# A change to a kernel

A Trainium2 kernel in raw Bass. Each change is traced through the code before it is run; then its result is given, and at the end why.

## The inputs

From the reference program:

~~~python
kernel_name = 'mk_gnn_resnorm_d1_gnn_r32_bd027d'
_drawn_inputs = setup_inputs
def setup_inputs(seed: int=0):
    np.random.seed(seed)
    _w = jnp.asarray
    def _rec_inputs():
        import jax
        import jax.numpy as jnp
        _gk = jax.random.key(seed)
        x = -0.000202 + 1 * jax.random.normal(jax.random.fold_in(_gk, 1), (50000, 128), jnp.float32)
        _s = jax.random.randint(jax.random.fold_in(_gk, 2), (12500,), 0, 50000, jnp.int32)
        _d = jax.random.randint(jax.random.fold_in(_gk, 3), (12500,), 0, 50000, jnp.int32)
        _loop = jnp.arange(50000, dtype=jnp.int32)
        src = jnp.concatenate([_s, _d, _loop])
        dst = jnp.concatenate([_d, _s, _loop])
        _o = jnp.argsort(dst, stable=True)
        src = src[_o]
        dst = dst[_o]
        return (x, src, dst)
    x, src, dst = _rec_inputs()
    def _L0_gnn_setup():
        import jax, jax.numpy as jnp
        import numpy as np
        NUM_LAYERS = 4
        HIDDEN = 128
        N_NODES = 50000
        N_EDGES = 25000
        def _gru_cell(inp, h, w_ih, w_hh, b_ih, b_hh):
            gi = inp @ w_ih.T + b_ih
            gh = h @ w_hh.T + b_hh
            i_r, i_z, i_n = jnp.split(gi, 3, axis=-1)
            h_r, h_z, h_n = jnp.split(gh, 3, axis=-1)
            r = jax.nn.sigmoid(i_r + h_r)
            z = jax.nn.sigmoid(i_z + h_z)
            n = jnp.tanh(i_n + r * h_n)
            return (1.0 - z) * n + z * h
        key = jax.random.key(seed)
        ks = jax.random.split(key, 8)
        s = 1.0 / np.sqrt(HIDDEN)
        node_embed = jax.random.normal(ks[0], (N_NODES, HIDDEN), dtype=jnp.float32)
        edge_index = jax.random.randint(ks[1], (2, N_EDGES), 0, N_NODES, dtype=jnp.int64)
        weight = jax.random.normal(ks[2], (NUM_LAYERS, HIDDEN, HIDDEN), dtype=jnp.float32) * s
        w_ih = jax.random.normal(ks[3], (3 * HIDDEN, HIDDEN), dtype=jnp.float32) * s
        w_hh = jax.random.normal(ks[4], (3 * HIDDEN, HIDDEN), dtype=jnp.float32) * s
        b_ih = jax.random.normal(ks[5], (3 * HIDDEN,), dtype=jnp.float32) * s
        b_hh = jax.random.normal(ks[6], (3 * HIDDEN,), dtype=jnp.float32) * s
        return {'node_embed': node_embed, 'edge_index': edge_index, 'weight': weight, 'w_ih': w_ih, 'w_hh': w_hh, 'b_ih': b_ih, 'b_hh': b_hh}
    _L0_gnn_all = _L0_gnn_setup()
    _L0_gnn_in = {k: v for k, v in _L0_gnn_all.items() if k in ('weight', 'w_ih', 'w_hh', 'b_ih', 'b_hh')}
    del _L0_gnn_all
    return {'x': x, 'src': src, 'dst': dst, 'L0_gnn_weight': _L0_gnn_in['weight'], 'L0_gnn_w_ih': _L0_gnn_in['w_ih'], 'L0_gnn_w_hh': _L0_gnn_in['w_hh'], 'L0_gnn_b_ih': _L0_gnn_in['b_ih'], 'L0_gnn_b_hh': _L0_gnn_in['b_hh']}
def setup_inputs(seed=0):
    import zlib
    import numpy as np
    out = dict(_drawn_inputs(seed))
    spreads = {}
    factors = {}
    for name, (base, spread) in spreads.items():
        noise = np.random.default_rng([zlib.crc32(name.encode()), seed]).standard_normal(out[name].shape)
        drawn = base * np.exp(spread * noise) if base else spread * noise
        out[name] = jnp.asarray(drawn.astype(out[name].dtype))
    for name, factor in factors.items():
        out[name] = (out[name] * factor).astype(out[name].dtype)
    return out
~~~

## The kernel

This version passes the check below. Parts that the changes do not touch are left out, as marked.

~~~python
from contextlib import ExitStack
import concourse.bass as bass
from concourse import mybir
F32 = mybir.dt.float32
F32R = mybir.dt.float32r
I32 = mybir.dt.int32
U8 = mybir.dt.uint8
ALU = mybir.AluOpType
ACT = mybir.ActivationFunctionType
P = 128
BANK = 512
D = 128
ROWS = 125
SIXTEENTHS = 112
RPP = 4
BLK = ROWS * RPP
CP = ROWS + 1
COLS = RPP * CP
# ... lines 19 to 25 left out
HALF = COLS // 2
RING = 5
UNROLL = 10
# ... lines 29 to 38 left out
ROWLAG = 2
OUTLAG = 9
PRE = 3
# ... lines 42 to 51 left out
def build(nc, x, src, dst, weight, w_ih, w_hh, b_ih, b_hh, out):
    N = x.shape[0]
    E = src.shape[0]
    L = weight.shape[0]
    NB = N // BLK
    GROUPS = NB // UNROLL
    TURNS = NB // RING
# ... lines 59 to 72 left out
    with ctx:
# ... lines 74 to 77 left out
        def sem(name):
            return ctx.enter_context(nc.semaphore(name))
        ident = sb("ident", [P, P])
# ... lines 81 to 90 left out
        bih = sb("bih", [P, 3])
        bhh = sb("bhh", [P, 3])
        bsum = sb("bsum", [P, 3])
# ... lines 94 to 130 left out
        before = sb("before", [CHUNK, CHUNK])
# ... lines 132 to 147 left out
        hT = sb("hT", [P, RING, COLS])
        h_hi = sb("h_hi", [P, RING, COLS], F32R)
        h_lo = sb("h_lo", [P, RING, COLS], F32R)
# ... lines 151 to 153 left out
        rg = sb("rg", [P, COLS])
        zg = sb("zg", [P, COLS])
        narg = sb("narg", [P, COLS])
        diff = sb("diff", [P, COLS])
        newT = sb("newT", [P, RING, COLS])
        o_rows = sb("o_rows", [ROWS, RING, RPP * D])
        x_rows = sb("x_rows", [ROWS, RING, RPP * D])
        y_rows = sb("y_rows", [ROWS, UNROLL, RPP * D])
        new_flat = newT[:, :, :].rearrange("p r n -> p (r n)")
# ... lines 163 to 168 left out
        bn = sb("bn", [ROWS, UNROLL, RPP, 6])
        mv = sb("mv", [ROWS, UNROLL, RPP, 4])
        veps = sb("veps", [ROWS, UNROLL, RPP])
        rstd = sb("rstd", [ROWS, UNROLL, RPP])
        nmr = sb("nmr", [ROWS, UNROLL, RPP])
        mhalf = sb("mhalf", [ROWS, RING, RPP])
        pH = ps("pH", BANK)
        pA = ps("pA", 2 * BANK)
        pR = ps("pR", BANK)
        pZ = ps("pZ", BANK)
        pHN = ps("pHN", BANK)
        pIN = ps("pIN", BANK)
        pO = ps("pO", BANK)
        sums_of = pA[:, 0:COLS]
        sel_at = [RPP * sum(hi - lo for lo, hi in SPANS[:j]) for j in range(TILES + 1)]
        def bank_of_rows(l, u):
            return (pO, pH)[u % 2 if l == L - 1 else 0]
        def n_bank(u):
            return (pIN[:, 0:COLS], pA[:, BANK:BANK + COLS])[u % 2]
        def of_rows(cols, j):
            return cols.rearrange("p (k r) -> p k r", k=RPP)[:, :, SPANS[j][0]:SPANS[j][1]]
        def first_sums(j):
            return of_rows((sums_of, n_bank(1), n_bank(0))[j], j)
        def selection(u, j):
            return sel[:, u % 2, sel_at[j]:sel_at[j + 1]].rearrange("p (k r) -> p k r", k=RPP)
# ... lines 194 to 211 left out
        s_store = [sem(f"rows_stored_{u}") for u in range(RING)]
        s_cstore = [sem(f"columns_stored_{u}") for u in range(RING)]
        s_pH = sem("h_transposed")
        s_hT = sem("h_copied")
        s_hhi = sem("h_high_parts")
        s_hlo = sem("h_low_parts")
        s_hlov = sem("h_low_parts_by_vector")
        s_ghi = sem("gathered_high_parts")
        s_glo = sem("gathered_low_parts")
        s_ahi = sem("agg_high_parts")
        s_alo = sem("agg_low_parts")
        s_ghi0 = sem("first_block_gathered_high_parts")
        s_glo0 = sem("first_block_gathered_low_parts")
        s_pA0 = sem("first_block_edges_summed")
# ... lines 226 to 231 stand in the diff
        s_agg = sem("agg_made")
        s_R = sem("r_product")
        s_Z = sem("z_product")
        s_HN = sem("hn_product")
        s_IN = sem("in_product")
        s_r = sem("r_gate")
        s_z = sem("z_gate")
        s_n = sem("n_gate")
        s_t1 = sem("r_times_hn")
        s_t2 = sem("n_argument")
        s_d = sem("h_minus_n")
        s_e = sem("z_times_difference")
        s_new = sem("new_state")
        s_pO = sem("state_transposed_back")
        s_o = sem("rows_ready")
# ... lines 247 to 267 left out
        def blocks(eng, step):
            for u in range(UNROLL):
                step(0, u, u == 0, False)
            with eng.Fori(1, GROUPS - 1) as i:
                for u in range(UNROLL):
                    step(i, u, False, False)
            for u in range(UNROLL):
                step(GROUPS - 1, u, False, u == UNROLL - 1)
        def after(i, u, k=1):
            i, u = i + (u + k) // UNROLL, (u + k) % UNROLL
            return UNROLL * i + u, u, i
        def on_from(l, i, u, k):
            if exists(i, u, k):
                b, v, j = after(i, u, k)
                return l, b, v, j
            if l < L - 1:
                return l + 1, (u + k) % UNROLL, (u + k) % UNROLL, 0
            return None
        def ends(tile):
# ... lines 287 to 292 stand in the diff
            if u % RING != at % RING:
                return None
            first = u - at
            hi, hu = i + first // UNROLL, first % UNROLL
            if isinstance(hi, int) and hi < 0:
                return None
            return slice(hu, hu + RING), turn(hi, hu)
        def exists(i, u, k):
            return not isinstance(i, int) or UNROLL * i + u + k < NB
        def exists_before(i, u, k):
            return not isinstance(i, int) or UNROLL * i + u >= k
# ... lines 304 to 308 left out
        def _(sp):
# ... lines 310 to 317 left out
            sp.dma_start(bih[:, :], b_ih.rearrange("(c o) -> o c", c=3), allow_slow_non_contiguous=True).then_inc(s_w, 16)
            sp.dma_start(bhh[:, :], b_hh.rearrange("(c o) -> o c", c=3), allow_slow_non_contiguous=True).then_inc(s_w, 16)
# ... lines 320 to 327 left out
            def load_columns(l, b, u):
                sp.dma_start(hT[:, u % RING, :], columns_of(columns[l], b)).then_inc(s_load[u % RING], 16)
            def store_columns(l, b, u):
                sp.wait_ge(s_new, l * NB + b + 1)
                sp.nop(nofuse=True)
                sp.dma_start(columns_of(columns[l + 1], b), newT[:, u % RING, :]).then_inc(s_cstore[u % RING], 16)
            def store(l, b, u, in_place=False):
                sp.wait_ge(s_o, l * NB + b + 1)
                sp.nop(nofuse=True)
                to = out if l == L - 1 else states[l + 1]
                for part in PARTS:
                    rows = y_rows[part, u, :] if in_place else o_rows[part, u % RING, :]
                    sp.dma_start(rows_of(to, b)[part, :], rows).then_inc(s_store[u % RING], 16)
            def fast_path():
                for l in range(L):
# ... lines 343 to 350 left out
                    def step(i, u, first, last):
                        b = UNROLL * i + u
# ... lines 353 to 369 left out
                        if l and exists(i, u, RING):
                            sp.wait_ge(s_d, l * NB + b + 1)
# ... lines 372 to 375 left out
                        if l < L - 1 and not exists(i, u, RING):
                            sp.wait_ge(s_d, l * NB + b + 1)
                            sp.wait_ge(s_cstore[u % RING], 16 * (TURNS * l + 1))
# ... lines 379 to 389 left out
                for u in range(RING):
                    sp.wait_ge(s_store[u], 32 * TURNS * L)
                    sp.wait_ge(s_cstore[u], 16 * TURNS * (L - 1))
            def general_path():
                sp.wait_ge(s_pH, PRE)
                for u in range(RING):
                    sp.wait_ge(s_xld[u], 32)
                for l in range(L):
                    if l:
                        sp.wait_ge(s_store[0], 32 * NB * l)
# ... lines 400 to 413 left out
                    def one(b, first):
                        if not (first and l == 0):
                            sp.wait_ge(s_store[0], 32 * (l * NB + b))
# ... lines 417 to 424 left out
                sp.wait_ge(s_store[0], 32 * NB * L)
# ... lines 426 to 432 left out
        def _(pool):
            nc.gpsimd.memset(dst_i[:, EC:EC + 1], N).then_inc(s_const, 1)
            nc.gpsimd.memset(ones[:, :], 1.0).then_inc(s_const, 1)
            nc.gpsimd.memset(ident[:, :], 0.0).then_inc(s_zero, 1)
# ... lines 437 to 463 left out
            def split_h(l, b, u, behind=None, whole=False, ready=1):
                cols = slice(0, COLS if whole or l == L - 1 else HALF)
                pool.wait_ge(s_hhi, l * NB + b + ready)
                if behind is not None:
                    pool.wait_ge(s_e, behind)
                nc.gpsimd.tensor_tensor(h_lo[:, u % RING, cols], hT[:, u % RING, cols], h_hi[:, u % RING, cols].bitcast(F32),
                                        ALU.subtract).then_inc(s_hlo, 1)
# ... lines 471 to 474 left out
            def gather(l, b, u, t, used):
# ... lines 476 to 480 left out
                else:
                    pool.wait_ge(s_idx[u % RING], 16 * (TURNS * l + t))
# ... lines 483 to 493 left out
            def fast_path():
                for l in range(L):
                    def step(i, u, first, last):
                        b = UNROLL * i + u
                        if first and l:
                            for v in range(RING):
                                pool.wait_ge(s_store[v], 32 * TURNS * l)
# ... lines 501 to 505 left out
                        half = half_done(i, u, RING + ROWLAG + 1) if l == L - 1 else None
# ... lines 507 to 544 left out
        def _(pe):
# ... lines 546 to 560 left out
            for l, bank in enumerate((pZ, pHN, pIN, pH)):
# ... lines 562 to 565 left out
            def turn_h(g, u, loaded, loads, start):
                pe.wait_ge(loaded, 16 * loads)
                at_least(s_hhi, g, start)
                for k in range(RPP):
                    last = nc.tensor.transpose(pH[:, k * CP:k * CP + ROWS], x_rows[:, u % RING, k * D:(k + 1) * D],
                                               ident[0:ROWS, 0:ROWS])
                last.then_inc(s_pH, 1)
            pe.wait_ge(s_v, V_WEIGHTS)
            for c in range(PRE):
                turn_h(c, c, s_xld[c % RING], 2, c == 0)
            pe.wait_ge(s_v, V_SLOTS)
            for j in range(TILES):
                nc.tensor.transpose(pA[:, j * NB:(j + 1) * NB], slot_dl[0:NB, j * P:(j + 1) * P], ident[0:NB, 0:NB])
            for j in range(TILES):
                last = nc.tensor.transpose(pA[:, BANK + j * NB:BANK + (j + 1) * NB],
                                           slot_src[0:NB, j * P:(j + 1) * P], ident[0:NB, 0:NB])
# ... lines 582 to 584 left out
            nc.tensor.matmul(pR[0:1, 0:1], checks[0:EP, :], ones[0:EP, 0:1], start=True, stop=True).then_inc(s_flag, 1)
# ... lines 586 to 612 left out
            def products_on_state(l, b, u, start, halves, ready=1):
                g = l * NB + b
                pe.wait_ge(s_hlo, g + ready)
                if halves:
                    pe.wait_ge(s_hlov, g + 1 - PRE)
                at_least(s_r, g, start)
                product(l, u, pR[:, 0:COLS], 0, ("state",), True, False)
                at_least(s_t1, g, start)
                product(l, u, pHN[:, 0:COLS], 2, ("state",)).then_inc(s_HN, 1)
            def sum_first(l, start):
                at_least(s_alo if l == L - 1 else s_agg, l * NB, start)
                if l == L - 1:
                    pe.wait_ge(s_hlo, l * NB + 1)
                    for j in range(TILES):
                        nc.tensor.matmul(first_sums(j), ident_r[:, :], of_rows(h_hi[:, 0, :], j), start=True, stop=False)
                        nc.tensor.matmul(first_sums(j), ident_r[:, :], of_rows(h_lo[:, 0, :], j), start=False, stop=False)
                pe.wait_ge(s_sel, l * NB + 1)
                for j in range(TILES):
                    pe.wait_ge(*of_first(j, s_ghi0, s_ghi, l))
                    nc.tensor.matmul(first_sums(j), g_hi[:, 0, j, :], selection(0, j), start=l < L - 1, stop=False)
                    pe.wait_ge(*of_first(j, s_glo0, s_glo, l))
                    nc.tensor.matmul(first_sums(j), g_lo[:, 0, j, :], selection(0, j), start=False,
                                     stop=True).then_inc(s_pA if ends(j) else s_pA0, 1)
            def r_on_sums(l, b, u):
                pe.wait_ge(s_alo, l * NB + b + 1)
                product(l, u, pR[:, 0:COLS], 0, ("in",), False, True).then_inc(s_R, 1)
            def n_on_sums(l, b, u, reused):
                if reused is not None:
                    pe.wait_ge(s_new, reused)
                product(l, u, n_bank(u), 2, ("in",)).then_inc(s_IN, 1)
            def z_product(l, b, u, start):
                at_least(s_z, l * NB + b, start)
                product(l, u, pZ[:, 0:COLS], 1, ("in", "state")).then_inc(s_Z, 1)
            def z_on_state(l, b, u, start):
                at_least(s_z, l * NB + b, start)
                product(l, u, pZ[:, 0:COLS], 1, ("state",), True, False)
            def z_on_sums(l, u):
                product(l, u, pZ[:, 0:COLS], 1, ("in",), False, True).then_inc(s_Z, 1)
            def turn_back(l, b, u, start, added=None):
                g = l * NB + b
                pe.wait_ge(s_new, g + 1)
                if l == L - 1:
                    if start:
                        pe.wait_ge(s_o, l * NB)
                    elif added is not None:
                        pe.wait_ge(s_y, added)
                else:
                    at_least(s_o, g, start and l == 0)
                bank = bank_of_rows(l, u)
                for k in range(RPP):
                    last = nc.tensor.transpose(bank[0:ROWS, k * D:(k + 1) * D], newT[:, u % RING, k * CP:k * CP + ROWS],
                                               ident[:, :])
                last.then_inc(s_pO, 1)
            def fast_path():
                for l in range(L):
                    def step(i, u, first, last):
                        b = UNROLL * i + u
                        start = first and l == 0
                        if first:
                            if l == 0:
                                turn_h(PRE, PRE, s_xld[PRE % RING], 2, False)
                        ramp = isinstance(i, int) and i == 0 and u < RAMP
                        products_on_state(l, b, u, start, l < L - 1 and (l > 0 or exists_before(i, u, PRE)))
                        if first:
# ... lines 677 to 684 left out
                        elif not ramp and exists(i, u, 2):
                            sum_edges(l, *after(i, u, 2)[:2], False)
                        if first:
# ... lines 688 to 690 left out
                        if ramp and u != 2:
                            nu = 5 if u == 3 else u + 1
                            sum_edges(l, nu, nu, False)
                        if not first:
                            pb, pu, _ = after(i, u, -1)
                            turn_back(l, pb, pu, isinstance(i, int) and pb == 0,
                                      pb - 1 if exists_before(i, u, 3) else None)
# ... lines 698 to 704 stand in the diff
                for l in range(L):
                    def edge_row(r, first):
                        k = l * NCH + r
                        pe.wait_ge(s_ediag, k + 1)
                        nc.tensor.matmul(pZ[0:CHUNK, 0:CHUNK], ones[0:CHUNK, 0:CHUNK], e_diag[:, :],
                                         start=True, stop=True).then_inc(s_ebc, 1)
                        pe.wait_ge(s_ev, 5 * k + 2)
                        pe.wait_ge(s_ego[l], 2 * 16 * (r + 1))
                        nc.tensor.matmul(pHN[0:CHUNK, 0:D], e_same[:, :], e_rows[:, :],
# ... lines 714 to 717 left out
                    def one(b, first):
                        start = first and l == 0
                        turn_h(PRE + l * NB + b, 0, s_load[0], l * NB + b + 1, False)
# ... lines 721 to 723 left out
                        for k in range(RPP):
                            last = nc.tensor.transpose(pA[:, k * CP:k * CP + ROWS], y_rows[:, 1, k * D:(k + 1) * D],
                                                       ident[0:ROWS, 0:ROWS])
                        last.then_inc(s_pA, 1)
                        products_on_state(l, b, 0, start, False, PRE + 1)
# ... lines 729 to 731 left out
                        turn_back(l, b, 0, first, b)
# ... lines 733 to 740 left out
        def _(act):
            act.wait_ge(s_const, 7)
            nc.scalar.copy(ident_r[:, :], ident[:, :]).then_inc(s_identr, 1)
            act.wait_ge(s_wt, 1)
            nc.scalar.copy(wT[:, :, :].rearrange("p l d -> p (l d)"), pH[:, 0:L * D]).then_inc(s_wtc, 1)
            nc.scalar.copy(wihT[:, :], pO[:, 0:3 * D]).then_inc(s_wtc, 1)
            nc.scalar.copy(whh_hi[:, :], pR[:, 0:3 * D]).then_inc(s_wtc, 1)
            for l, bank in enumerate((pZ, pHN, pIN, pH)):
                act.wait_ge(s_wf, l + 1)
                nc.scalar.copy(wf_hi[:, l, :], bank[:, 0:3 * D]).then_inc(s_wfc, 1)
            def copy_turned(g, u):
                act.wait_ge(s_pH, g + 1)
                nc.scalar.copy(hT[:, u % RING, :], pH[:, 0:COLS]).then_inc(s_hT, 1)
                nc.scalar.copy(h_hi[:, u % RING, :], pH[:, 0:COLS]).then_inc(s_hhi, 1)
            for c in range(PRE):
                copy_turned(c, c)
            def high_h(l, b, u, loads):
                if l == 0:
                    copy_turned(b, u)
                else:
                    act.wait_ge(s_load[u % RING], 16 * loads)
                    nc.scalar.copy(h_hi[:, u % RING, :], hT[:, u % RING, :]).then_inc(s_hhi, 1)
            def high_gathered(l, b, u, t):
                act.wait_ge(s_gath[u % RING], 16 * TILES * (TURNS * l + t + 1 if u % RING else (TURNS - 1) * l + t))
                nc.scalar.copy(g_hi[:, u % 2, :, :].rearrange("p j d -> p (j d)"),
                               gath[:, u % RING, :, :].rearrange("p j d -> p (j d)")).then_inc(s_ghi, 1)
            def widen(l, b, u):
# ... lines 768 to 770 left out
                nc.scalar.copy(sel[:, u % 2, :], sel8[:, bass.ds(b, 1), :].rearrange("p o c -> p (o c)")).then_inc(s_sel, 1)
            def high_part(l, b, u, summed=False):
                act.wait_ge(s_pA if summed else s_agg, l * NB + b + 1)
                nc.scalar.copy(a_hi[:, u % RING, :], sums_of if summed else aggT[:, :]).then_inc(s_ahi, 1)
            def first_gathered(l, j):
                act.wait_ge(s_gath0[j], 16 * (l + 1))
                nc.scalar.copy(g_hi[:, 0, j, :], gath[:, 0, j, :]).then_inc(s_ghi if ends(j) else s_ghi0, 1)
            def first_high_part(l, j):
                act.wait_ge(*of_first(j, *((s_pA0, s_pA) if l == L - 1 else (s_agg0, s_agg)), l))
                nc.scalar.copy(of_rows(a_hi[:, 0, :], j),
                               first_sums(j) if l == L - 1 else of_rows(aggT[:, :], j)).then_inc(s_ahi if ends(j) else s_ahi0, 1)
            def r_gate(l, b, u, start):
                g = l * NB + b
                if not start:
                    act.wait_ge(s_t1, g)
                act.wait_ge(s_R, g + 1)
                nc.scalar.activation(rg[:, :], pR[:, 0:COLS], ACT.Sigmoid, bias=bsum[:, 0:1]).then_inc(s_r, 1)
            def n_gate(l, b, u):
                act.wait_ge(s_t2, l * NB + b + 1)
                nc.scalar.activation(n_bank(u), narg[:, :], ACT.Tanh, bias=bih[:, 2:3]).then_inc(s_n, 1)
# ... lines 791 to 796 stand in the diff
                    act.wait_ge(s_store[u % RING], 32 * stored)
                nc.scalar.copy(o_rows[:, u % RING, :], pO[0:ROWS, 0:RPP * D]).then_inc(s_o, 1)
            def normalise(u, stored, shifted, part):
                if part == 0:
                    act.wait_ge(s_store[u % RING], 32 * stored)
                    act.wait_ge(s_nmr, shifted)
                for k in range(part * RPP // 2, (part + 1) * RPP // 2):
                    last = nc.scalar.activation(o_rows[:, u % RING, k * D:(k + 1) * D], y_rows[:, u, k * D:(k + 1) * D],
                                                ACT.Identity, bias=nmr[:, u, k:k + 1], scale=rstd[:, u, k:k + 1])
                if part:
                    last.then_inc(s_o, 1)
            def normalise_in_place(u, shifted, columns):
                act.wait_ge(s_nmr, shifted)
                for k in range(columns):
                    row = y_rows[:, u, k * D:(k + 1) * D]
                    last = nc.scalar.activation(row, row, ACT.Identity, bias=nmr[:, u, k:k + 1], scale=rstd[:, u, k:k + 1])
                last.then_inc(s_o, 1)
            def fast_path():
                for l in range(L):
                    final = l == L - 1
                    lag = OUTLAG if final else 2
                    def earlier(t):
                        return None if l == 0 and isinstance(t, int) and t == 0 else TURNS * l + t
                    def rows(i, u):
                        if not final and exists_before(i, u, lag):
                            pb, pu, pi = after(i, u, -lag)
                            rows_out(l, pb, pu, earlier(turn(pi, pu)))
                    def normal(i, u, part):
                        if final and exists_before(i, u, lag):
                            pb, pu, pi = after(i, u, -lag)
                            normalise(pu, earlier(turn(pi, pu)), turn(pi, pu) + 1, part)
                    def step(i, u, first, last):
                        b = UNROLL * i + u
                        if first:
                            for c in range(2):
                                widen(l, c, c)
                            first_gathered(l, 0)
                            first_gathered(l, 1)
                            first_high_part(l, 0)
                            first_gathered(l, 2)
                            first_high_part(l, 1)
                            first_high_part(l, 2)
# ... lines 839 to 845 stand in the diff
                            rows(i, u)
                            if u == 3:
                                widen(l, 5, 5)
                        coming = on_from(l, i, u, PRE)
                        if coming:
                            nl, nb, nu, ni = coming
                            high_h(nl, nb, nu, TURNS * (nl - 1) + turn(ni, nu) + 1)
                            if nl == l and not ramp:
                                high_gathered(l, nb, nu, turn(ni, nu))
                                if not final:
                                    widen(l, nb, nu)
                        if ramp and u == 0:
                            high_gathered(l, 1, 1, 0)
                        if ramp and u == 1:
                            widen(l, 3, 3)
                        if ramp and u == 2:
                            widen(l, 4, 4)
# ... lines 863 to 876 stand in the diff
                        if ramp and u == 0:
                            high_part(l, 1, 1, final)
                            widen(l, 2, 2)
                        if ramp and u == 1:
                            high_gathered(l, 3, 3, 0)
                        if ramp and u == 3:
                            high_gathered(l, 6, 6, 1)
                            high_part(l, 5, 5, final)
                            widen(l, 6, 6)
                    blocks(act, step)
                    for k in range(lag, 0, -1):
# ... lines 888 to 895 stand in the diff
                    def one(b, first):
                        copy_turned(PRE + l * NB + b, 0)
                        high_part(l, b, 0)
                        r_gate(l, b, 0, first and l == 0)
                        n_gate(l, b, 0)
                        z_gate(l, b, 0)
                        if l < L - 1:
                            rows_out(l, b, 0, None if first and l == 0 else l * NB + b)
# ... lines 904 to 914 left out
        def _(dve):
# ... lines 916 to 921 left out
            n_ = slice(0, NB)
# ... lines 923 to 928 left out
            done(v.scalar_tensor_tensor(onehot[0:EP, :], start_row[0:EP, :], cand[0:EP, 0:1], beyond[0:EP, :],
                                        ALU.is_gt, ALU.subtract))
# ... lines 931 to 933 left out
            for j in range(TILES):
                last = v.tensor_scalar(tmp_c[n_, j, 0:MF], found[:, j, 0:MF], range_start[n_, j:j + 1], None,
                                       ALU.is_lt, ALU.add, accum_out=stat[n_, 4 + j:5 + j])
            done(last)
            done(v.tensor_tensor(stat[n_, 8:8 + TILES], found[:, :, MF], stat[n_, 4:4 + TILES], ALU.add))
            done(v.tensor_scalar(stat[n_, 12:12 + TILES], stat[n_, 8:8 + TILES], -1.0, 0.0, ALU.add, ALU.max))
# ... lines 940 to 942 left out
            done(v.tensor_tensor(wide_a[0:EP, :], dst_i[0:EP, 1:EC + 1], dst_i[0:EP, 0:EC], ALU.subtract))
            done(v.tensor_tensor(wide_b[0:EP, :], src_i[0:EP, :], dst_i[0:EP, 0:EC], ALU.not_equal))
            done(v.scalar_tensor_tensor(wide_c[0:EP, :], wide_a[0:EP, :], 1.0, wide_b[0:EP, :],
                                        ALU.is_equal, ALU.mult, accum_out=sums[0:EP, 0:1]))
            done(v.tensor_scalar(wide_c[0:EP, :], wide_a[0:EP, :], 0.0, None, ALU.is_equal, ALU.add,
                                 accum_out=sums[0:EP, 1:2]))
            done(v.tensor_scalar(wide_c[0:EP, :], wide_a[0:EP, :], 1.0, None, ALU.is_equal, ALU.add,
# ... lines 950 to 952 left out
            for j in range(TILES):
                last = v.tensor_scalar(tmp_a[n_, j, :], win_dst[n_, j, 0:WIN], range_start[n_, j:j + 1], None, ALU.subtract)
            done(last)
            done(v.scalar_tensor_tensor(tmp_c[n_, :, :], tmp_a[n_, :, :], 0.0, tmp_b[n_, :, :], ALU.is_ge, ALU.mult))
            for j in range(TILES):
                last = v.scalar_tensor_tensor(tmp_b[n_, j, :], tmp_a[n_, j, :], float(WIDTHS[j]), tmp_c[n_, j, :],
                                              ALU.is_lt, ALU.mult, accum_out=sums[n_, 4 + j:5 + j])
# ... lines 960 to 1023 left out
            done(v.tensor_copy(flag_i[0:1, 0:1], pR[0:1, 0:1]))
            assert steps[0] == V_FLAG
            def low_gathered(l, b, u):
                dve.wait_ge(s_ghi, l * NB + b + 1)
                v.tensor_tensor(g_lo[:, u % 2, :, :], gath[:, u % RING, :, :], g_hi[:, u % 2, :, :].bitcast(F32),
                                ALU.subtract).then_inc(s_glo, 1)
            def low_h(l, b, u):
                dve.wait_ge(s_hhi, l * NB + b + 1)
                v.tensor_tensor(h_lo[:, u % RING, HALF:COLS], hT[:, u % RING, HALF:COLS],
                                h_hi[:, u % RING, HALF:COLS].bitcast(F32), ALU.subtract).then_inc(s_hlov, 1)
            def low_part(l, b, u, summed=False):
# ... lines 1035 to 1037 left out
                v.tensor_tensor(a_lo[:, u % RING, :], sums_of if summed else aggT[:, :], a_hi[:, u % RING, :].bitcast(F32),
                                ALU.subtract).then_inc(s_alo, 1)
            def aggregate(l, b, u, start=False):
# ... lines 1041 to 1045 left out
                v.tensor_tensor(aggT[:, :], sums_of, hT[:, u % RING, :], ALU.add).then_inc(s_agg, 1)
            def first_low_gathered(l, j):
                dve.wait_ge(*of_first(j, s_ghi0, s_ghi, l))
                v.tensor_tensor(g_lo[:, 0, j, :], gath[:, 0, j, :], g_hi[:, 0, j, :].bitcast(F32),
                                ALU.subtract).then_inc(s_glo if ends(j) else s_glo0, 1)
            def first_aggregate(l, j, start):
# ... lines 1052 to 1055 left out
                v.tensor_tensor(of_rows(aggT[:, :], j), first_sums(j), of_rows(hT[:, 0, :], j),
                                ALU.add).then_inc(s_agg if ends(j) else s_agg0, 1)
            def first_low_part(l, j):
# ... lines 1059 to 1061 left out
                v.tensor_tensor(of_rows(a_lo[:, 0, :], j), first_sums(j) if l == L - 1 else of_rows(aggT[:, :], j),
                                of_rows(a_hi[:, 0, :].bitcast(F32), j), ALU.subtract).then_inc(s_alo if ends(j) else s_alo0, 1)
            def r_times_hn(l, b, u):
                g = l * NB + b
                dve.wait_ge(s_HN, g + 1)
                dve.wait_ge(s_r, g + 1)
                v.scalar_tensor_tensor(narg[:, :], pHN[:, 0:COLS], bhh[:, 2:3], rg[:, :],
                                       ALU.add, ALU.mult).then_inc(s_t1, 1)
            def n_argument(l, b, u):
                g = l * NB + b
                dve.wait_ge(s_IN, g + 1)
                dve.wait_ge(s_t1, g + 1)
                v.tensor_tensor(narg[:, :], n_bank(u), narg[:, :], ALU.add).then_inc(s_t2, 1)
            def difference(l, b, u):
                dve.wait_ge(s_n, l * NB + b + 1)
                v.tensor_tensor(diff[:, :], hT[:, u % RING, :], n_bank(u), ALU.subtract).then_inc(s_d, 1)
            def product(l, b, u):
                g = l * NB + b
                dve.wait_ge(s_z, g + 1)
                dve.wait_ge(s_d, g + 1)
                v.tensor_tensor(diff[:, :], zg[:, :], diff[:, :], ALU.mult).then_inc(s_e, 1)
            def new_state(l, b, u, stored=None, turned=None):
                g = l * NB + b
                if stored is not None:
                    dve.wait_ge(s_cstore[u % RING], 16 * stored)
                if turned is not None:
# ... lines 1088 to 1093 stand in the diff
                if written is not None:
                    dve.wait_ge(s_o, written)
                v.scalar_tensor_tensor(y_rows[:, u, :], x_rows[:, xu, :], 2.0,
                                       bank_of_rows(L - 1, u)[0:ROWS, 0:RPP * D], ALU.mult, ALU.add).then_inc(s_y, 1)
            def row_stats(b, u):
                dve.wait_ge(s_y, b + 1)
                for k in range(RPP):
                    last = v.bn_stats(bn[:, u, k, :], y_rows[:, u, k * D:(k + 1) * D])
                last.then_inc(s_bn, 1)
            def moments(s, k, blocks_done):
                dve.wait_ge(s_bn, blocks_done)
                v.tensor_tensor(mv[:, s, :, 0], bn[:, s, :, 1], bn[:, s, :, 4], ALU.add)
                v.scalar_tensor_tensor(mv[:, s, :, 1], bn[:, s, :, 2], D * EPS, bn[:, s, :, 5], ALU.add, ALU.add)
                v.tensor_tensor(mv[:, s, :, 2], bn[:, s, :, 1], bn[:, s, :, 4], ALU.subtract).then_inc(s_mv, 1)
            def squared_difference(s, k):
                dve.wait_ge(s_mv, 2 * k + 1)
                v.scalar_tensor_tensor(mv[:, s, :, 3], mv[:, s, :, 2], 0.25, mv[:, s, :, 2],
                                       ALU.mult, ALU.mult).then_inc(s_mv, 1)
            def variance(s, k):
                dve.wait_ge(s_mv, 2 * k + 2)
                v.scalar_tensor_tensor(veps[:, s, :], mv[:, s, :, 1], 1.0 / D, mv[:, s, :, 3],
                                       ALU.mult, ALU.add).then_inc(s_eps, 1)
            def shift(s, k):
                dve.wait_ge(s_rstd, k + 1)
                v.scalar_tensor_tensor(nmr[:, s, :], mv[:, s, :, 0], -0.5, rstd[:, s, :],
                                       ALU.mult, ALU.mult).then_inc(s_nmr, 1)
            def fast_path():
                for l in range(L):
                    final = l == L - 1
                    def renew(b, u, i):
                        g = l * NB + b
                        t = turn(i, u)
                        again = not (isinstance(t, int) and t == 0 and l == 0)
                        new_state(l, b, u, (TURNS * l + t if not final else TURNS * l) if again else None,
                                  g - RING + 1 if again else None)
                    def remainder(b, u, i):
                        later = not (isinstance(i, int) and i == 0)
                        residual(b, u, u % RING, TURNS + turn(i, u) + 1, l * NB + b - UNROLL + 1 if later else None)
                    def step(i, u, first, last):
                        b = UNROLL * i + u
                        if first:
# ... lines 1135 to 1139 left out
                            if not final:
# ... lines 1141 to 1143 left out
                            if not final:
                                first_aggregate(l, 1, l == 0)
                            first_low_gathered(l, 2)
                            first_low_part(l, 1)
                            if not final:
                                first_aggregate(l, 2, l == 0)
                            first_low_part(l, 2)
                        added = final and exists_before(i, u, ROWLAG)
                        half = half_done(i, u, RING + ROWLAG) if final else None
                        shifted = half_done(i, u, OUTLAG) if final else None
# ... lines 1154 to 1159 stand in the diff
                        if shifted:
                            shift(*shifted)
                        if not first and not last:
                            renew(*after(i, u, -1))
                        n_argument(l, b, u)
                        if ramp and u == 0:
                            low_gathered(l, 1, 1)
# ... lines 1167 to 1174 left out
                        if not final and summed:
                            aggregate(l, *summed)
                        if half:
                            moments(*half, RING * (half[1] + 1))
# ... lines 1179 to 1183 left out
                        if half:
                            squared_difference(*half)
                        if not ramp and exists(i, u, 3):
                            low_gathered(l, *after(i, u, 3)[:2])
                        coming = on_from(l, i, u, PRE)
                        coming = coming if coming and coming[0] < L - 1 else None
                        if coming and not ramp and not last:
                            low_h(*coming[:3])
                        if summed:
                            low_part(l, *summed, final)
                        if ramp and u == 3 and not final:
# ... lines 1195 to 1198 left out
                        if coming and ramp:
                            low_h(*coming[:3])
                        if half:
                            variance(*half)
                        if ramp and u == 1:
                            low_gathered(l, 3, 3)
                        if ramp and u == 3:
                            low_part(l, 5, 5, final)
# ... lines 1207 to 1210 left out
                        if last:
                            renew(b, u, i)
                            if coming:
                                low_h(*coming[:3])
                    blocks(dve, step)
                    if final:
                        def last_rows(k):
                            u = UNROLL - k
                            dve.wait_ge(s_nmr, turn(GROUPS - 1, u) + (1 if k > LATE else 2))
                            for c in range(RPP // 2, RPP):
                                row = y_rows[:, u, c * D:(c + 1) * D]
                                last = v.tensor_scalar(row, row, rstd[:, u, c:c + 1], nmr[:, u, c:c + 1], ALU.mult, ALU.add)
# ... lines 1223 to 1240 left out
            def general_path():
                dve.wait_ge(s_zero, 7)
                v.memset(pA[:, 0:COLS], 0.0).then_inc(s_clear, 1)
                for l in range(L):
                    def edge_row(r, first):
# ... lines 1246 to 1249 left out
                        v.tensor_scalar(e_diag[:, :], ident[0:CHUNK, 0:CHUNK], e_dstf[:, :], None,
                                        ALU.mult).then_inc(s_ediag, 1)
# ... lines 1252 to 1258 left out
                        v.scalar_tensor_tensor(e_at[:, :], e_dup[:, :], 65536.0, e_dstf[:, :],
                                               ALU.mult, ALU.add).then_inc(s_ev, 1)
                        dve.wait_ge(s_esum, k + 1)
                        v.tensor_tensor(e_new[:, :], pHN[0:CHUNK, 0:D], e_old[:, :], ALU.add).then_inc(s_ev, 1)
# ... lines 1263 to 1306 left out
~~~

## The check

Each version is built for the chip and then run in the instruction-level simulator with its race detector on. The run must end, and the outputs must be finite and agree with the reference within bounds. A version can fail by a data race, a semaphore race, a deadlock, NaN or inf, wrong values, a read of memory that it has not written, or a refusal by the build. The simulator fills memory that was never written with NaN and refuses most reads of bytes that still belong to an earlier tile.

## Change 1, to the kernel above

~~~diff
--- before.py
+++ after.py
@@ -226,6 +226,15 @@
         s_agg0 = sem("first_block_agg_made")
         s_ahi0 = sem("first_block_agg_high_parts")
         s_alo0 = sem("first_block_agg_low_parts")
+        s_r_half = sem("last_block_r_first_half")
+        s_t1_half = sem("last_block_r_times_hn_first_half")
+        s_t2_half = sem("last_block_n_argument_first_half")
+        s_n_half = sem("last_block_n_first_half")
+        s_z_half = sem("last_block_z_first_half")
+        s_d_half = sem("last_block_difference_first_half")
+        s_e_half = sem("last_block_product_first_half")
+        s_new_half = sem("last_block_state_first_half")
+        s_pO_half = sem("last_block_turned_back_first_half")
         s_sel8 = sem("selection_bytes_built")
         s_sel = sem("selection_widened")
         s_pA = sem("edges_summed")
@@ -287,6 +296,14 @@
             return tile == TILES - 1
         def of_first(tile, parts, whole, l):
             return (whole, l * NB + 1) if ends(tile) else (parts, (TILES - 1) * l + tile + 1)
+        def of_half(p, half, whole, l):
+            return (whole, (l + 1) * NB) if p else (half, l + 1)
+        def half_cols(p):
+            return slice(p * HALF, (p + 1) * HALF)
+        def last_n_bank(p):
+            return (pHN, pR)[p][:, half_cols(p)]
+        def last_rows_bank(p):
+            return (pH, pIN)[p][0:ROWS, 0:RPP // 2 * D]
         def turn(i, u):
             return UNROLL // RING * i + u // RING
         def half_done(i, u, at):
@@ -698,7 +715,15 @@
                         if l == 0 and exists(i, u, 4):
                             nb, nu, ni = after(i, u, 4)
                             turn_h(nb, nu, s_xld[nu % RING], 2 * (turn(ni, nu) + 1), False)
-                        if last:
+                        if last and l < L - 1:
+                            for p in range(2):
+                                pe.wait_ge(*of_half(p, s_new_half, s_new, l))
+                                for k in range(RPP // 2):
+                                    c = half_cols(p).start + k * CP
+                                    turned = nc.tensor.transpose(last_rows_bank(p)[:, k * D:(k + 1) * D],
+                                                                 newT[:, u % RING, c:c + ROWS], ident[:, :])
+                                turned.then_inc(s_pO if p else s_pO_half, 1)
+                        elif last:
                             turn_back(l, b, u, False, b - 1)
                     blocks(pe, step)
             def general_path():
@@ -791,6 +816,28 @@
             def z_gate(l, b, u):
                 act.wait_ge(s_Z, l * NB + b + 1)
                 nc.scalar.activation(zg[:, :], pZ[:, 0:COLS], ACT.Sigmoid, bias=bsum[:, 1:2]).then_inc(s_z, 1)
+            def last_r(l, p):
+                if p == 0:
+                    act.wait_ge(s_t1, (l + 1) * NB - 1)
+                    act.wait_ge(s_R, (l + 1) * NB)
+                nc.scalar.activation(rg[:, half_cols(p)], pR[:, half_cols(p)], ACT.Sigmoid,
+                                     bias=bsum[:, 0:1]).then_inc(s_r if p else s_r_half, 1)
+            def last_n(l, p):
+                act.wait_ge(*of_half(p, s_t2_half, s_t2, l))
+                nc.scalar.activation(last_n_bank(p), narg[:, half_cols(p)], ACT.Tanh,
+                                     bias=bih[:, 2:3]).then_inc(s_n if p else s_n_half, 1)
+            def last_z(l, p):
+                if p == 0:
+                    act.wait_ge(s_Z, (l + 1) * NB)
+                nc.scalar.activation(zg[:, half_cols(p)], pZ[:, half_cols(p)], ACT.Sigmoid,
+                                     bias=bsum[:, 1:2]).then_inc(s_z if p else s_z_half, 1)
+            def last_rows_out(l, stored):
+                u = UNROLL - 1
+                act.wait_ge(s_store[u % RING], 32 * stored)
+                for p in range(2):
+                    act.wait_ge(*of_half(p, s_pO_half, s_pO, l))
+                    last = nc.scalar.copy(o_rows[:, u % RING, p * RPP // 2 * D:(p + 1) * RPP // 2 * D], last_rows_bank(p))
+                last.then_inc(s_o, 1)
             def rows_out(l, b, u, stored):
                 act.wait_ge(s_pO, l * NB + b + 1)
                 if stored is not None:
@@ -839,7 +886,12 @@
                         ramp = isinstance(i, int) and i == 0 and u < RAMP
                         if not ramp:
                             rows(i, u)
-                        r_gate(l, b, u, first and l == 0)
+                        halves = last and not final
+                        if halves:
+                            for p in range(2):
+                                last_r(l, p)
+                        else:
+                            r_gate(l, b, u, first and l == 0)
                         if ramp:
                             if u == 1:
                                 high_gathered(l, 2, 2, 0)
@@ -863,14 +915,20 @@
                         if ramp and u == 3:
                             high_gathered(l, 5, 5, 1)
                         normal(i, u, 0)
-                        n_gate(l, b, u)
+                        if halves:
+                            for p in range(2):
+                                last_n(l, p)
+                                last_z(l, p)
+                        else:
+                            n_gate(l, b, u)
                         if ramp and u:
                             high_part(l, *after(i, u, 1)[:2], final)
                         if ramp and u == 2:
                             high_gathered(l, 4, 4, 0)
                         if not ramp and exists(i, u, 2):
                             high_part(l, *after(i, u, 2)[:2], final)
-                        z_gate(l, b, u)
+                        if not halves:
+                            z_gate(l, b, u)
                         if final and not ramp and exists(i, u, 3):
                             widen(l, *after(i, u, 3)[:2])
                         normal(i, u, 1)
@@ -888,8 +946,10 @@
                         pb, pu, pi = after(GROUPS, 0, -k)
                         if final:
                             normalise_in_place(pu, turn(pi, pu) + (1 if k > LATE else 2), RPP if k > RING else RPP // 2)
+                        elif k > 1:
+                            rows_out(l, pb, pu, earlier(turn(pi, pu)))
                         else:
-                            rows_out(l, pb, pu, earlier(turn(pi, pu)))
+                            last_rows_out(l, earlier(turn(pi, pu)))
             def general_path():
                 act.wait_ge(s_hlo, PRE)
                 for l in range(L):
@@ -1088,6 +1148,33 @@
                     dve.wait_ge(s_pO, turned)
                 dve.wait_ge(s_e, g + 1)
                 v.tensor_tensor(newT[:, u % RING, :], diff[:, :], n_bank(u), ALU.add).then_inc(s_new, 1)
+            def last_n_argument(l):
+                dve.wait_ge(s_HN, (l + 1) * NB)
+                for p in range(2):
+                    dve.wait_ge(*of_half(p, s_r_half, s_r, l))
+                    v.scalar_tensor_tensor(narg[:, half_cols(p)], pHN[:, half_cols(p)], bhh[:, 2:3], rg[:, half_cols(p)],
+                                           ALU.add, ALU.mult).then_inc(s_t1 if p else s_t1_half, 1)
+                dve.wait_ge(s_IN, (l + 1) * NB)
+                for p in range(2):
+                    dve.wait_ge(*of_half(p, s_t1_half, s_t1, l))
+                    v.tensor_tensor(narg[:, half_cols(p)], n_bank(UNROLL - 1)[:, half_cols(p)], narg[:, half_cols(p)],
+                                    ALU.add).then_inc(s_t2 if p else s_t2_half, 1)
+            def last_state(l, stored):
+                u = UNROLL - 1
+                for p in range(2):
+                    dve.wait_ge(*of_half(p, s_n_half, s_n, l))
+                    v.tensor_tensor(diff[:, half_cols(p)], hT[:, u % RING, half_cols(p)], last_n_bank(p),
+                                    ALU.subtract).then_inc(s_d if p else s_d_half, 1)
+                    dve.wait_ge(*of_half(p, s_z_half, s_z, l))
+                    dve.wait_ge(*of_half(p, s_d_half, s_d, l))
+                    v.tensor_tensor(diff[:, half_cols(p)], zg[:, half_cols(p)], diff[:, half_cols(p)],
+                                    ALU.mult).then_inc(s_e if p else s_e_half, 1)
+                    if p == 0:
+                        dve.wait_ge(s_cstore[u % RING], 16 * stored)
+                        dve.wait_ge(s_pO, (l + 1) * NB - RING)
+                    dve.wait_ge(*of_half(p, s_e_half, s_e, l))
+                    v.tensor_tensor(newT[:, u % RING, half_cols(p)], diff[:, half_cols(p)], last_n_bank(p),
+                                    ALU.add).then_inc(s_new if p else s_new_half, 1)
             def residual(b, u, xu, loads, written=None):
                 dve.wait_ge(s_pO, (L - 1) * NB + b + 1)
                 dve.wait_ge(s_xld[u % RING], 32 * loads)
@@ -1154,6 +1241,11 @@
                         ramp = isinstance(i, int) and i == 0 and u < RAMP
                         if last:
                             renew(*after(i, u, -1))
+                        if last and not final:
+                            last_n_argument(l)
+                            last_state(l, TURNS * l + turn(i, u))
+                            low_h(*on_from(l, i, u, PRE)[:3])
+                            return
                         r_times_hn(l, b, u)
                         if ramp and u == 1:
                             low_gathered(l, 2, 2)
~~~

### Trace

1. Hunks in order.
- Nine new semaphores, `s_r_half` to `s_pO_half`.
- Helpers: `of_half`, `half_cols` (columns 0:252 and 252:504, HALF = 4·126/2 = 252), `last_n_bank` (pHN first half, pR second half), `last_rows_bank` (pH and pIN, columns 0:256, 125 rows).
- PE: at `last and l < L - 1`, two half transposes of newT into pH and pIN.
- ACT: `last_r`, `last_n`, `last_z`, `last_rows_out`, called for the last block of layers below the final one; the k = 1 drain becomes `last_rows_out`.
- DVE: `last_n_argument`, `last_state`, then an unguarded `low_h(*on_from(l, i, u, PRE)[:3])` and `return`.

2. Counts of `of_half`. L is 4 (NUM_LAYERS) and NB = 50000/500 = 100, so the branch runs for l = 0, 1, 2, at b = 99, u = 9, slot 4. For p = 0 it waits on the half semaphore at l + 1, and that semaphore gains one per layer. For p = 1 it waits on the whole semaphore at (l+1)·100, which the p = 1 instruction brings to exactly that. The whole semaphores therefore still gain 100 per layer, s_pO and s_o included.

3. r and n argument. `last_r` waits `s_t1` at 100l + 99 and `s_R` at 100(l+1), as `r_gate` would. DVE t1 half p waits s_r_half or s_r; t2 half p waits the matching t1 half. The tensor operands carry one PSUM input each (pHN with rg, then n_bank(9), which is pA's second bank, with narg), which the Trainium skill's page on PSUM allows. The new outputs into PSUM are fp32. These are legal.

4. Can `last_n(0)` write pHN while DVE still reads pHN's other half, a bank conflict? DVE issues t1 half 0, t1 half 1, t2 half 0. ACT waits `s_t2_half`, raised on completion of t2 half 0. The Trainium skill's VectorE page says a next op does not start until the pipe empties, and t1 half 1 sits ahead in that strict FIFO. Its read of pHN is then over. For p = 1, pR was read by `last_r`, whose `s_r` precedes s_t1, then s_t2, which ACT waits for. PE's products into pR and pHN precede s_R and s_HN. No conflict remains here.

5. pR and pHN in the next layer. `products_on_state` for block 0 waits only s_r and s_t1, which now come before the n halves. However PE's own queue first holds the last transposes, which wait `s_new` at 100(l+1), and that follows DVE's final reads of last_n_bank(0) and (1). `pe.wait_ge(*of_half(p, s_new_half, s_new, l))` closes it.

6. State ordering on DVE. The product and newT wait for s_d, s_e or their halves. The writes of newT slot 4 wait `s_cstore[4]` at 16·(20l+19) and `s_pO` at 100(l+1) − 5; the original `renew` passes TURNS·l + t and g − RING + 1, the same numbers with g = 100l + 99. Those match.

7. New use of pIN by rows. PE's p = 1 transposes write pIN[0:125, 0:256] after s_new at 100(l+1), behind block 98's reads of pIN. ACT copies pIN out in `last_rows_out` and raises s_o. What next writes pIN? `first_sums(2)` is n_bank(0), which is pIN. For layers 1 and 2 the tile matmuls wait s_ghi0 or s_ghi, raised by ACT's `first_gathered`, which is issued behind `last_rows_out`. For l = 3, `sum_first` first runs `nc.tensor.matmul(first_sums(j), ident_r[:, :], ..., start=True, stop=False)` for all three j after only `s_alo` ≥ 300 and `s_hlo` ≥ 301. s_alo reached 300 before block 99's r product. s_hlo 301 comes from Pool after s_hhi 301, which ACT raised at step u = 7. Neither follows the copy. `products_on_state` of (3, 0) waits s_hlo 301, s_r 300 and s_t1 300, none of which follows it either. So the identity matmul into pIN and ACT's read of pIN have no printed order. The call of `sum_first` is in lines left out, so a wait standing there could order it; in print this is a PSUM race.

8. pH. The p = 0 transposes write pH. At l = 0 its last reader is `copy_turned(99)`, whose s_hhi leads through s_hlo to the products and so to s_new. Its next writer is `turn_back` in layer 3 for odd u; PE's earlier turn_back of block 0 waits `s_o` ≥ 300. In layers 1 and 2, turn_back of block 0 waits s_o at g. This bank holds.

9. DVE's tail. The old step had `coming = coming if coming and coming[0] < L - 1 else None`, and only then, at `last`, `low_h`. The new branch has `low_h(*on_from(l, i, u, PRE)[:3])` with no such test, under `last and not final`. By hand: exists(9, 9, 3) is 90 + 9 + 3 = 102 < 100, false, so on_from returns (l+1, 2, 2, 0).
- l = 0: low_h(1, 2, 2), as before.
- l = 1: low_h(2, 2, 2), as before.
- l = 2: low_h(3, 2, 2), formerly skipped because 3 < 3 is false.

10. Does that extra call collide? It writes `h_lo[:, 2, 252:504]` after `s_hhi` ≥ 303 and raises s_hlov. Pool's split_h uses `cols = slice(0, COLS if whole or l == L - 1 else HALF)`, so for layer 3 Pool writes all 504 columns of each slot it splits, after s_hhi ≥ 303 for block 2 and, if `behind` is given, an s_e count. Two engines then write h_lo[:, 2, 252:504], and neither waits for the other: Pool waits on no s_hlov in split_h, and low_h waits on no s_hlo. PE in layer 3 has `halves` false by `l < L - 1 and ...`, so its products on the state of block (3, 2) wait on no s_hlov. The values are identical, but the accesses are unordered. Pool's calls to split_h are in omitted lines; since PE waits s_hlo at g + 1, some split of block (3, 2) must happen, and the body makes it full width.

11. Remaining places. The `return` skips r_times_hn, n_argument, edge work and renew for the last block; exists(9, 9, 1) is false, so the lookahead work is empty, and `renew(*after(i, u, -1))` stays above the branch. ACT's `last_n(1)` waits s_t2, which DVE reaches without needing z, and DVE's half 0 needs `last_z(0)`, issued ahead of `last_n(1)`. No cycle appears.

12. Weighing. Arithmetic, counts and progress hold up. Two unordered overlaps stand: the doubled write of h_lo slot 2 at the passage from layer 2 to layer 3, present on every schedule because no wait joins the writers, and the pIN read against layer 3's identity matmuls. The former is the surer, and the deleted guard has no substitute in print. Values would probably agree, so the race detector is expected to stop this version with a data race.

Verdict before the run: it fails with a data race (chance of passing: 5 in 100).

### Result

The version failed with a data race.

~~~text
RaceCondition: Single-core race (core 0)
WRITE(h_lo) without proper synchronization with prior op WRITE(h_lo) which is Pool instruction #1228, but this WRITE is only synchronized with Pool instructions through #1225.
Prior Instruction I-4193 :  PL TensorTensor wait:S[z_times_difference]>=299 out=[dt.float32r@h_lo_set+1008:[[2520, 128], [1, 504]]] in=[dt.float32@hT_set+1008:[[2520, 128], [1, 504]], dt.float32@h_hi_set+1008:[[2520, 128], [1, 504]]] op=AluOpType.subtract  update:S[h_low_parts]++1
Current Instruction I-16813 : DVE TensorTensor wait:S[h_high_parts]>=303 out=[dt.float32r@h_lo_set+1260:[[2520, 128], [1, 252]]] in=[dt.float32@hT_set+1260:[[2520, 128], [1, 252]], dt.float32@h_hi_set+1260:[[2520, 128], [1, 252]]] op=AluOpType.subtract  update:S[h_low_parts_by_vector]++1
  Fil
~~~

## Trying a fix

Step 10 found it: Pool's full-width I-4193 and DVE's I-16813, waiting for 303, both write `h_lo` slot 2; DVE is synchronized with Pool only through #1225, short of #1228. Restoring the layer guard removes the duplicate. Step 7's `pIN` overlap needs `s_o` at 300 before layer 3's identity matmuls.

~~~diff
--- before.py
+++ after.py
@@ -640,4 +640,5 @@
                 at_least(s_alo if l == L - 1 else s_agg, l * NB, start)
                 if l == L - 1:
+                    pe.wait_ge(s_o, l * NB)
                     pe.wait_ge(s_hlo, l * NB + 1)
                     for j in range(TILES):
@@ -1245,5 +1246,6 @@
                             last_n_argument(l)
                             last_state(l, TURNS * l + turn(i, u))
-                            low_h(*on_from(l, i, u, PRE)[:3])
+                            if l < L - 2:
+                                low_h(*on_from(l, i, u, PRE)[:3])
                             return
                         r_times_hn(l, b, u)
~~~

Only layers 0 and 1 now call `low_h` at their end, so Pool alone splits layer 3's slots and no reader misses a count. The `s_o` wait orders ACT's last `pIN` copy before the identity matmuls; its 300 is reached without any layer 3 product, so no cycle arises. Left-out edge and selection lines could still hide an overlap with the new bank uses. Chance of passing: 85 in 100.

The patched version passed the check.

The pass confirms that the guard removes the reported overlap and that no other failure showed in the check; the patched version was not run on a chip. It cures the fault and gives up only DVE's redundant half split for layer 3. The `s_o` wait was not tested alone: "needs `s_o` at 300" rests on the left-out call of `sum_first`. It holds back the state part of layer 3's first sums until layer 2's last rows are copied.

## Why change 1 failed

The code's own division of work decides: Pool alone splits layer 3, because `l == L - 1` selects `COLS` in `split_h`. Before the change, `coming[0] < L - 1` kept DVE out; that line now stands behind the new `return`.

Both writers subtract the same operands, so equal bytes are likely. The run did not compare the two engines' float32r results bit for bit, so chip harm from this pair is unclear.

The trace in hindsight. Steps 9 and 10 decided it, with the right pair and columns.

Step 8 is false in "Its next writer is `turn_back` in layer 3 for odd u": for l = 0 and 1 the next writer of pH is the half transpose ending layer l + 1. The wait it names next, `turn_back` of block 0 on `s_o` in layers 1 and 2, is real: that call writes pO, but by PE's queue order its wait also covers the half transposes into pH, so the conclusion on this bank stands.

Step 12 is false in "the deleted guard": it still stands, bypassed by `return`. Step 10 states "The values are identical" as fact, which neither the code nor the message shows. Step 5's "waits only s_r and s_t1" leaves out `s_hlo` and, in layers 1 and 2, `s_hlov`; its conclusion stands.

Step 4 quotes the pipe rule without the page's exception that an instruction not held "starts earlier"; the strict FIFO it also cites remains.

Step 7 rested on the unprinted call of `sum_first`. The patched version adds `pe.wait_ge(s_o, l * NB)`, which orders that pIN pair whatever the omitted lines hold. The message does not name the pair, and no run shows whether it alone fails.

To carry over. When a special case for the last iteration returns early, check that each filter that governed a call and now stands behind the return still holds for that call where it is made above it, and evaluate the lookahead at the passage into the final layer, where another engine may own the whole slot.
